# A change to a kernel

A Trainium2 kernel in Tile for eight cores. Each change is traced through the code before it is run; then its result is given, and at the end why.

## The inputs

From the reference program:

~~~python
kernel_name = 'mk_macaron_d1_jaxref_r8_138754'
~~~

The reference program's inputs, by name, type and shape, before any split over the cores:

~~~text
L0_attn_x: bfloat16 [2, 1024, 128]
L0_attn_Wq: bfloat16 [128, 128]
L0_attn_bq: bfloat16 [128]
L0_attn_Wk: bfloat16 [128, 1024]
L0_attn_bk: bfloat16 [1024]
L0_attn_Wv: bfloat16 [128, 1024]
L0_attn_bv: bfloat16 [1024]
L0_attn_Wo: bfloat16 [1024, 128]
L0_attn_bo: bfloat16 [128]
L0_attn_Wc: bfloat16 [8, 64]
L0_ffn_group_centroids: bfloat16 [8, 128]
L0_ffn_expert_centroids: bfloat16 [32, 128]
L0_ffn_bias: bfloat16 [32]
L0_ffn_wg: bfloat16 [32, 128, 256]
L0_ffn_wu: bfloat16 [32, 128, 256]
L0_ffn_wd: bfloat16 [32, 256, 128]
L0_ffn_sg: bfloat16 [128, 256]
L0_ffn_su: bfloat16 [128, 256]
L0_ffn_sd: bfloat16 [256, 128]
~~~

## The kernel

This version passes the check below.

~~~python
import contextlib
import numpy as np
import concourse.bass as bass
from concourse import mybir
F32 = mybir.dt.float32
BF = mybir.dt.bfloat16
AF = mybir.ActivationFunctionType
OP = mybir.AluOpType
AX = mybir.AxisListType
R8 = ("core_a", "core_b", "hbm")
GROUPS = [list(range(8))]
E, G, H, D = 32, 8, 256, 128
CAP = 320
def input_shard_spec():
    return {
        "L0_attn_x": (None, R8, None),
        "L0_attn_Wq": (None, R8),
        "L0_attn_bq": (R8,),
        "L0_attn_Wk": (None, R8),
        "L0_attn_Wv": (None, R8),
    }
def kernel(tc, ins, outs):
    nc = tc.nc
    st = contextlib.ExitStack()
    with st:
        st.enter_context(tc.manual_schedule(engines={mybir.EngineType.PE, mybir.EngineType.DVE}))
        clock = [0.0]
        chains = []
        def spawn(gen, delay=0.0):
            chains.append([clock[0] + delay, gen])
        nested = [False]
        def tick(dt):
            clock[0] += dt
            if nested[0]:
                return
            nested[0] = True
            due = [c for c in chains if c[0] <= clock[0]]
            for c in due:
                with tc.high_priority():
                    lat = next(c[1], None)
                if lat is None:
                    chains.remove(c)
                else:
                    c[0] = clock[0] + lat
            nested[0] = False
        def drain(gen):
            if nested[0]:
                for _ in gen:
                    pass
                chains[:] = [c for c in chains if c[1] is not gen]
            while any(c[1] is gen for c in chains):
                tick(0.25)
        cst = st.enter_context(tc.sbuf_pool(name="cst", bufs=1))
        sb = st.enter_context(tc.sbuf_pool(name="sb", bufs=1))
        ps = st.enter_context(tc.psum_pool(name="ps", bufs=1))
        dram = st.enter_context(tc.tile_pool(name="dram", bufs=3, space=bass.MemoryType.DRAM))
        def psA(name, shape=(128, 512), dt=F32):
            return ps.tile(list(shape), dt, name=name, tag="A", bufs=6)
        def psX(name, shape, dt=F32):
            return ps.tile(list(shape), dt, name=name, tag="X", bufs=2)
        def after(dmas, mm):
            for d in dmas:
                tc.add_manual_dep(d.ins, mm.ins.name, mybir.DependencyInfo(
                    mybir.DependencyClass.Sync, mybir.DependencyReason.DATA), reason="pace the weight loads")
        x_bf = cst.tile([128, 2, D], BF, name="x_bf")
        cent_bf = cst.tile([G + E, D], BF, name="cent_bf")
        sgu = cst.tile([128, 2, H], BF, name="sgu")
        bias_bf = cst.tile([128, E], BF, name="bias_bf")
        nc.sync.dma_start(out=x_bf[:], in_=ins["L0_attn_x"].rearrange("b p d -> p b d"))
        nc.scalar.dma_start(out=cent_bf[0:G, :], in_=ins["L0_ffn_group_centroids"][:, :])
        nc.sync.dma_start(out=cent_bf[G:, :], in_=ins["L0_ffn_expert_centroids"][:, :])
        nc.scalar.dma_start(out=bias_bf[:], in_=ins["L0_ffn_bias"][:].unsqueeze(0).broadcast_to([128, E]))
        nc.sync.dma_start(out=sgu[:, 0, :], in_=ins["L0_ffn_sg"][:, :])
        nc.sync.dma_start(out=sgu[:, 1, :], in_=ins["L0_ffn_su"][:, :])
        wg = cst.tile([128, E, H], BF, name="wg")
        wu = cst.tile([128, E, H], BF, name="wu")
        wd = cst.tile([128, E, 2, D], BF, name="wd")
        sd = cst.tile([128, 2, D], BF, name="sd")
        warm = cst.tile([128, 512], BF, name="warm")
        nc.vector.memset(warm[:], 0.0)
        dum = cst.tile([128, 1], F32, name="dum")
        nc.vector.memset(dum[:], 0.0)
        nc.scalar.activation(out=dum[:], in_=dum[:], func=AF.Silu)
        pwm = psA("pwm")
        def warmup(n):
            for _ in range(n):
                nc.tensor.matmul(pwm[:], lhsT=warm[:, 0:128], rhs=warm[:], start=True, stop=True)
        def wload(c0, c1):
            a = nc.sync.dma_start(out=wg[:, c0:c1, :], in_=ins["L0_ffn_wg"][c0:c1].rearrange("e d h -> d e h"))
            b = nc.sync.dma_start(out=wu[:, c0:c1, :], in_=ins["L0_ffn_wu"][c0:c1].rearrange("e d h -> d e h"))
            return [a, b]
        def wdload(c0, c1):
            return [nc.sync.dma_start(
                out=wd[:, c0:c1, :, :], in_=ins["L0_ffn_wd"][c0:c1].rearrange("e (p j) d -> p e j d", j=2))]
        wload(0, 2)
        wload(2, 4)
        wload(4, 8)
        nc.sync.dma_start(out=sd[:], in_=ins["L0_ffn_sd"].rearrange("(p j) d -> p j d", j=2))
        wload(8, 12)
        wload(12, 16)
        wload(16, 20)
        tab = np.zeros((8, 8, 128), np.float32)
        for r in range(8):
            tab[r, :r, :] = 1.0
        tabd = nc.inline_tensor(tab)
        rmask = cst.tile([8, 128], F32, name="rmask")
        pid = nc.sync.partition_id()
        nc.sync.dma_start(out=rmask[:], in_=tabd[bass.ds(pid, 1), :, :].rearrange("o k m -> (o k) m"))
        idb = cst.tile([128, 128], BF, name="idb")
        idf = cst.tile([128, 128], F32, name="idf")
        for t in (idb, idf):
            nc.gpsimd.memset(t[:], 0.0)
            nc.gpsimd.affine_select(out=t[:], in_=t[:], compare_op=OP.not_equal, fill=1.0, base=0,
                                    pattern=[[-1, 128]], channel_multiplier=1)
        cpow = cst.tile([128, 2], F32, name="cpow")
        nc.vector.memset(cpow[:], -0.5)
        ones_bf = cst.tile([128, 128], BF, name="ones_bf")
        nc.vector.memset(ones_bf[:], 1.0)
        ones8 = cst.tile([8, 128], F32, name="ones8")
        nc.vector.memset(ones8[:], 1.0)
        tri = cst.tile([128, 128], BF, name="tri")
        x0 = sb.tile([128, 2, D], F32, name="x0")
        def ln_stats(xt, bs, nm):
            n = len(bs)
            s6 = sb.tile([128, n, 6], F32, name="s6" + nm)
            mv = sb.tile([128, n, 2], F32, name="mv" + nm)
            rstd = sb.tile([128, n], F32, name="rstd" + nm)
            ve = sb.tile([128, n], F32, name="ve" + nm)
            for k, b in enumerate(bs):
                nc.vector.bn_stats(out=s6[:, k, :], in_=xt[:, b, :])
            for k, b in enumerate(bs):
                nc.vector.bn_aggr(out=mv[:, k, :], in_=s6[:, k, :])
            nc.vector.tensor_scalar(out=ve[:], in0=mv[:, :, 1], scalar1=1e-5, scalar2=None, op0=OP.add)
            nc.gpsimd.tensor_tensor(out=rstd[:], in0=ve[:], in1=cpow[:, 0:n], op=OP.pow)
            return mv, rstd
        ch = cst.tile([128, G + E], BF, name="ch")
        cl = cst.tile([128, G + E], BF, name="cl")
        def centroids():
            n = G + E
            c6 = sb.tile([n, 6], F32, name="c6")
            cmv = sb.tile([n, 2], F32, name="cmv")
            cn = sb.tile([n, D], F32, name="cn")
            css = sb.tile([n, 1], F32, name="css")
            crn = sb.tile([n, 1], F32, name="crn")
            nc.vector.bn_stats(out=c6[:], in_=cent_bf[:])
            nc.vector.bn_aggr(out=cmv[:], in_=c6[:])
            nc.vector.scalar_tensor_tensor(out=css[:], in0=cmv[:, 0:1], scalar=cmv[:, 0:1], in1=cmv[:, 1:2], op0=OP.mult, op1=OP.add)
            nc.vector.tensor_scalar(out=css[:], in0=css[:], scalar1=float(D), scalar2=1e-24, op0=OP.mult, op1=OP.max)
            nc.gpsimd.tensor_tensor(out=crn[:], in0=css[:], in1=cpow[0:n, 0:1], op=OP.pow)
            yield
            nc.vector.tensor_scalar(out=cn[:], in0=cent_bf[:], scalar1=cmv[:, 0:1], scalar2=crn[:], op0=OP.subtract, op1=OP.mult)
            pc = psA("pc", [128, n])
            nc.tensor.transpose(pc[:], cn[:], idf[0:n, 0:n])
            nc.scalar.copy(out=ch[:], in_=pc[:])
            nc.vector.tensor_tensor(out=cl[:], in0=pc[:], in1=ch[:], op=OP.subtract)
        class Moe:
            def __init__(self, xt, bs, nm, n_early, n_pe, chunks, prior=None, src=None):
                self.n_pe, self.chunks = n_pe, chunks
                self.xt, self.bs, self.nm, self.n_early, self.prior = xt, bs, nm, n_early, prior
                self.src = xt if src is None else src
                self.n = len(bs)
                self.slow = 1.0
                self.ngated = 0
                self.W = 128 * self.n
                self.misc = psA
                self.acc = {}
                self.nacc = {b: 0 for b in bs}
            def stats(self):
                nm, n, W, xt = self.nm, self.n, self.W, self.src
                self.mv, self.rstd = ln_stats(xt, self.bs, nm)
                if xt is x_bf:
                    pr = psA("pr" + nm, [128, n, 128], BF)
                    for k, b in enumerate(self.bs):
                        nc.tensor.transpose(pr[:, k, :], xt[:, b, :], idb[:])
                    self.sT = [sb.tile([128, W], BF, name="xr" + nm)]
                    nc.scalar.copy(out=self.sT[0][:], in_=pr[:].rearrange("p k t -> p (k t)"))
            def normed(self):
                nm, n, W, xt, mv, rstd = self.nm, self.n, self.W, self.src, self.mv, self.rstd
                raw = xt is x_bf
                dt = BF if raw else F32
                xh = sb.tile([128, n, D], dt, name="xh" + nm)
                for k, b in enumerate(self.bs):
                    nc.vector.tensor_scalar(out=xh[:, k, :], in0=xt[:, b, :], scalar1=mv[:, k, 0:1],
                                            scalar2=rstd[:, k:k + 1], op0=OP.subtract, op1=OP.mult)
                self.xh = xh
            def turned(self):
                nm, n, W, xh = self.nm, self.n, self.W, self.xh
                raw = self.src is x_bf
                dt = BF if raw else F32
                ident = idb if raw else idf
                self.xT = sb.tile([128, W], BF, name="xT" + nm)
                pT = psA("pT" + nm, [128, n, 128], dt)
                for k in range(n):
                    nc.tensor.transpose(pT[:, k, :], xh[:, k, :], ident[:])
                pTf = pT[:].rearrange("p k t -> p (k t)")
                nc.scalar.copy(out=self.xT[:], in_=pTf)
                if not raw:
                    xTl = sb.tile([128, W], BF, name="xTl" + nm)
                    nc.vector.tensor_tensor(out=xTl[:], in0=pTf, in1=self.xT[:], op=OP.subtract)
                    self.sT = [self.xT, xTl]
            def inverse(self):
                nm, n, mv, rstd = self.nm, self.n, self.mv, self.rstd
                raw = self.src is x_bf
                n2 = sb.tile([128, n], F32, name="n2" + nm)
                self.inv = sb.tile([128, n], F32, name="inv" + nm)
                nc.vector.tensor_tensor(out=n2[:], in0=rstd[:], in1=rstd[:], op=OP.mult)
                nc.vector.scalar_tensor_tensor(out=n2[:], in0=n2[:], scalar=float(D), in1=mv[:, :, 1], op0=OP.mult, op1=OP.mult)
                nc.vector.tensor_scalar(out=n2[:], in0=n2[:], scalar1=1e-24, scalar2=None, op0=OP.max)
                nc.gpsimd.tensor_tensor(out=self.inv[:], in0=n2[:], in1=cpow[:, 0:n], op=OP.pow)
                if raw:
                    nc.gpsimd.tensor_tensor(out=self.inv[:], in0=self.inv[:], in1=rstd[:], op=OP.mult)
            def scores(self):
                nm, n = self.nm, self.n
                psc = self.misc("psc" + nm, [128, n, G + E])
                for k in range(n):
                    pairs = [(self.sT[0], ch), (self.sT[0], cl)] + [(t, ch) for t in self.sT[1:]]
                    for q, (t, c) in enumerate(pairs):
                        nc.tensor.matmul(psc[:, k, :], lhsT=t[:, k * 128:(k + 1) * 128], rhs=c[:],
                                         start=(q == 0), stop=(q == len(pairs) - 1))
                self.psc = psc
            def select(self):
                nm, n, sc = self.nm, self.n, self.psc
                t8 = sb.tile([128, n, 8], F32, name="t8" + nm)
                pen = sb.tile([128, n, G], F32, name="pen" + nm)
                bp = sb.tile([128, n, E], F32, name="bp" + nm)
                mk = sb.tile([128, n, E], F32, name="mk" + nm)
                e8 = sb.tile([128, n, 8], F32, name="e8" + nm)
                msk = sb.tile([128, n, E], BF, name="msk" + nm)
                self.msk = msk
                for k in range(n):
                    nc.vector.max(out=t8[:, k, :], in_=sc[:, k, 0:G])
                for k in range(n):
                    nc.vector.tensor_scalar(out=pen[:, k, :], in0=sc[:, k, 0:G], scalar1=t8[:, k, 3:4], scalar2=-1e9,
                                            op0=OP.is_lt, op1=OP.mult)
                for k in range(n):
                    nc.vector.tensor_tensor(
                        out=bp[:, k, :].rearrange("p (g q) -> p g q", q=4),
                        in0=bias_bf[:].rearrange("p (g q) -> p g q", q=4),
                        in1=pen[:, k, :].unsqueeze(2).broadcast_to([128, G, 4]), op=OP.add)
                for k in range(n):
                    nc.vector.scalar_tensor_tensor(out=mk[:, k, :], in0=sc[:, k, G:], scalar=self.inv[:, k:k + 1],
                                                   in1=bp[:, k, :], op0=OP.mult, op1=OP.add)
                for k in range(n):
                    nc.vector.max(out=e8[:, k, :], in_=mk[:, k, :])
                for k in range(n):
                    nc.vector.tensor_scalar(out=msk[:, k, :], in0=mk[:, k, :], scalar1=e8[:, k, 3:4], scalar2=None, op0=OP.is_ge)
                self.mk, self.e8 = mk, e8
            def count(self):
                nm, n, msk, mk, e8 = self.nm, self.n, self.msk, self.mk, self.e8
                pct = self.misc("pct" + nm, [1, n * E])
                mm = nc.tensor.matmul(pct[:], lhsT=ones_bf[:, 0:1], rhs=msk[:].rearrange("p k e -> p (k e)"), start=True, stop=True)
                if self is A:
                    after(wdload(12, 16) + wdload(0, 4), mm)
                cnt = sb.tile([1, n * E], F32, name="cnt" + nm)
                self.cnts = sb.tile([8, n * E], F32, name="cnts" + nm)
                nc.vector.tensor_copy(out=cnt[:], in_=pct[:])
                with tc.collective(replica_groups=GROUPS, shared_outs=[self.cnts[:]], sems=1) as cc:
                    (recv,) = cc.sems
                    inc = cc.remote_dma_broadcast_einops(self.cnts[:], cnt[:], remote_sem=recv, repeat="R p f -> S (R p) f")
                    cc.wait_inc(recv, inc, acquire=[self.cnts[:]])
                nb = sb.tile([128, n], F32, name="nb" + nm)
                nc.gpsimd.tensor_scalar(out=nb[:], in0=e8[:, :, 0], scalar1=-0.5, scalar2=None, op0=OP.mult)
                th = sb.tile([128, n, E], F32, name="th" + nm)
                for k in range(n):
                    nc.scalar.activation(out=th[:, k, :], in_=mk[:, k, :], func=AF.Tanh, scale=0.5, bias=nb[:, k:k + 1])
                om = sb.tile([128, n, E], F32, name="om" + nm)
                self.exs = sb.tile([128, n, E], F32, name="exs" + nm)
                nc.gpsimd.tensor_scalar(out=om[:], in0=th[:], scalar1=-1.0, scalar2=1.0, op0=OP.mult, op1=OP.add)
                nc.gpsimd.tensor_scalar(out=th[:], in0=th[:], scalar1=1.0, scalar2=None, op0=OP.add)
                yield 1.4
                nc.vector.reciprocal(out=om[:], in_=om[:])
                nc.gpsimd.tensor_tensor(out=th[:], in0=th[:], in1=om[:], op=OP.mult)
                nc.gpsimd.tensor_tensor(out=self.exs[:], in0=th[:], in1=msk[:], op=OP.mult)
                yield 1.0
                self.den = sb.tile([128, n], F32, name="den" + nm)
                nc.vector.tensor_reduce(out=self.den[:], in_=self.exs[:], axis=AX.X, op=OP.add)
                nc.vector.reciprocal(out=self.den[:], in_=self.den[:])
            def position(self):
                nm, n, W = self.nm, self.n, self.W
                pos = self.misc("pos" + nm, [128, n, E])
                for k, b in enumerate(self.bs):
                    mms = [(tri[:], self.msk[:, k, :]), (rmask[:], self.cnts[:, k * E:(k + 1) * E])]
                    if b == 1:
                        first = self.cnts[:, 0:E] if n == 2 else self.prior.cnts[:, 0:E]
                        mms.append((ones8[:], first))
                    for q, (l, r) in enumerate(mms):
                        self.pos_mm = nc.tensor.matmul(pos[:, k, :], lhsT=l, rhs=r, start=(q == 0), stop=(q == len(mms) - 1))
                self.pos = pos
                if self is A:
                    after(wdload(16, 20) + wdload(4, 8) + wdload(8, 12), self.pos_mm)
            def weigh(self):
                nm, n, pos = self.nm, self.n, self.pos
                fl = lambda t: t[:].rearrange("p k e -> p (k e)")
                den = self.den
                gk = sb.tile([128, n, E], F32, name="gk" + nm)
                gate = sb.tile([128, n, E], BF, name="gate" + nm)
                nc.vector.scalar_tensor_tensor(out=fl(gk), in0=fl(pos), scalar=float(CAP), in1=fl(self.exs), op0=OP.is_lt, op1=OP.mult)
                nc.vector.tensor_tensor(out=gate[:], in0=gk[:], in1=den[:].unsqueeze(2).broadcast_to([128, n, E]), op=OP.mult)
                self.gate = gate
            def gates(self):
                nm, n, W, gate = self.nm, self.n, self.W, self.gate
                e0, nk = self.n_early, self.n_pe
                self.gb = sb.tile([128, E, W], BF, name="gb" + nm, tag="gb%d" % n, bufs=3 - n)
                per = 512 // W
                for e in range(e0, e0 + nk, per):
                    pg = psA("pgb", [128, per, W])
                    for k in range(per):
                        for t in range(n):
                            nc.tensor.matmul(pg[:, k, t * 128:(t + 1) * 128],
                                             lhsT=gate[:, t, e + k:e + k + 1].broadcast_to([128, 128]), rhs=idb[:], start=True, stop=True)
                    nc.scalar.copy(out=self.gb[:, e:e + per, :], in_=pg[:])
                pgt = self.misc("pgt" + nm, [E, n, 128], BF)
                for k in range(n):
                    nc.tensor.transpose(pgt[:, k, :], gate[:, k, :], idb[:])
                gT = sb.tile([E, W], BF, name="gT" + nm)
                nc.vector.tensor_copy(out=gT[:], in_=pgt[:].rearrange("e k t -> e (k t)"))
                gd = dram.tile([E, W], BF, name="gd" + nm)
                nc.sync.dma_start(out=gd[:], in_=gT[:])
                reads = []
                for c, step in self.chunks:
                    reads.append(nc.sync.dma_start(out=self.gb[:, c:c + step, :],
                                      in_=gd[c:c + step, :].unsqueeze(0).broadcast_to([128, step, W])))
                if self is A:
                    after(wload(22, 24) + wdload(20, 24) + wload(24, 28) + wdload(24, 28)
                          + wload(28, 32) + wdload(28, 32), reads[0])
            def up(self, es, c0, c1, evac_u=False):
                w = c1 - c0
                m = len(es)
                N = m * 2 * w
                pgt = psA("pg")
                put = psA("pu")
                pg = pgt[:, 0:N].rearrange("p (e j t) -> p e j t", e=m, j=2)
                pu = put[:, 0:N].rearrange("p (e j t) -> p e j t", e=m, j=2)
                gated = es[0] is not None and es[0] >= self.n_early
                xg = None
                if gated:
                    xg = sb.tile([128, m, w], BF, name="xg", bufs=6)
                    e0 = es[0]
                    eng = nc.vector if self.ngated < 2 else nc.gpsimd
                    self.ngated += 1
                    eng.tensor_tensor(out=xg[:], in0=self.xT[:, c0:c1].unsqueeze(1).broadcast_to([128, m, w]),
                                            in1=self.gb[:, e0:e0 + m, c0:c1], op=OP.mult)
                for k, e in enumerate(es):
                    wv_ = (sgu[:, 0, :] if e is None else wg[:, e, :]).rearrange("p (q j) -> p j q", j=2)
                    for j in range(2):
                        nc.tensor.matmul(pg[:, k, j, :], lhsT=wv_[:, j, :], rhs=self.xT[:, c0:c1], start=True, stop=True)
                for k, e in enumerate(es):
                    wv_ = (sgu[:, 1, :] if e is None else wu[:, e, :]).rearrange("p (q j) -> p j q", j=2)
                    for j in range(2):
                        self.last = nc.tensor.matmul(pu[:, k, j, :], lhsT=wv_[:, j, :],
                                                     rhs=(xg[:, k, :] if gated else self.xT[:, c0:c1]), start=True, stop=True)
                def post():
                    s = sb.tile([128, 512], BF, name="s", bufs=4)
                    nc.scalar.activation(out=s[:, 0:N], in_=pgt[:, 0:N], func=AF.Silu)
                    if es[0] is None or gated:
                        h = sb.tile([128, 512], BF, name="h", bufs=6)
                    else:
                        h = sb.tile([128, 512], BF, name="hraw", bufs=20)
                    uin = put
                    if evac_u:
                        uin = sb.tile([128, 512], BF, name="u", bufs=4)
                        nc.scalar.copy(out=uin[:, 0:N], in_=put[:, 0:N])
                    nc.vector.tensor_tensor(out=h[:, 0:N], in0=s[:, 0:N], in1=uin[:, 0:N], op=OP.mult)
                    return h[:, 0:N].rearrange("p (e j t) -> p e j t", e=m, j=2)
                return post
            def gate_h(self, es, h, c0, c1):
                w = c1 - c0
                m = len(es)
                if True:
                    hg = sb.tile([128, m, 2, w], BF, name="hg", bufs=4)
                    for k, e in enumerate(es):
                        nc.vector.tensor_tensor(out=hg[:, k], in0=h[:, k],
                                                in1=self.gb[:, e, c0:c1].unsqueeze(1).broadcast_to([128, 2, w]), op=OP.mult)
                    return hg
            def down(self, es, h, c0, c1):
                w = c1 - c0
                for k, e in enumerate(es):
                    for j in range(2):
                        wj = sd[:, j, :] if e is None else wd[:, e, j, :]
                        for t in range(w // 128):
                            b = self.bs[c0 // 128 + t]
                            if b not in self.acc:
                                self.acc[b] = psX("acc" + self.nm, [128, 128])
                            n = self.nacc[b]
                            mm = nc.tensor.matmul(self.acc[b][:], lhsT=h[:, k, j, t * 128:(t + 1) * 128], rhs=wj,
                                             start=(n == 0), stop=(n == 2 * (E + 1) - 1))
                            self.nacc[b] += 1
                            self.last = mm
            def finish(self, b, xo):
                nc.vector.scalar_tensor_tensor(out=xo, in0=self.acc[b][:], scalar=0.5, in1=self.xt[:, b, :], op0=OP.mult, op1=OP.add)
            def chain(self):
                slow = self.slow
                self.stats()
                yield 1.1 * slow
                self.normed()
                yield 0.25 * slow
                self.turned()
                self.inverse()
                yield 0.6 * slow
                yield from self.routing()
            def routing(self):
                self.scores()
                yield 0.2
                self.select()
                yield 1.6 * self.slow
                yield from self.count()
                yield 1.2 * self.slow
                self.position()
                yield 0.25
                self.weigh()
                yield 0.4
                self.gates()
        x1 = sb.tile([128, 2, D], F32, name="x1")
        NA = 12
        NJ = 20
        A = Moe(x0, [0, 1], "a", n_early=NA, n_pe=8, chunks=[(0, 4), (4, 8), (20, 4), (24, 8)], src=x_bf)
        class Stream:
            def __init__(self):
                self.wait, self.acts, self.nu = [], [], 0
            def act(self, lag):
                while len(self.wait) > lag:
                    M, es, post, c0, c1, keep = self.wait.pop(0)
                    h = post()
                    if keep is not None:
                        keep(es, h)
                    else:
                        self.acts.append((M, es, h, c0, c1))
            def downs(self, lag):
                while len(self.acts) > lag:
                    M, es, h, c0, c1 = self.acts.pop(0)
                    M.down(es, h, c0, c1)
                    for b in M.bs:
                        if M.nacc.get(b) == 2 * (E + 1):
                            del M.nacc[b]
                            M.done(b)
                    tick(0.26 if len(es) * (c1 - c0) > 128 else 0.13)
            def unit(self, M, es, c0, c1, keep=None, dt=0.53):
                self.nu += 1
                post = M.up(es, c0, c1, evac_u=(self.nu % 2 == 0))
                self.wait.append((M, es, post, c0, c1, keep))
                tick(dt)
                self.act(1)
            def early(self, M, lst, n, c0, c1):
                for _ in range(min(n, len(lst))):
                    es, h = lst.pop(0)
                    self.acts.append((M, es, M.gate_h(es, h, c0, c1), c0, c1))
            def flush(self):
                self.act(0)
                yield 0.9
                while self.acts:
                    self.downs(len(self.acts) - 1)
                    yield 0.1
        warmup(18)
        A.stats()
        cen = centroids()
        next(cen)
        warmup(4)
        A.normed()
        A.turned()
        for _ in cen:
            pass
        A.inverse()
        nc.gpsimd.tensor_copy(out=x0[:], in_=x_bf[:])
        nc.gpsimd.affine_select(out=tri[:], in_=ones_bf[:], compare_op=OP.is_gt, fill=0.0, base=0,
                                pattern=[[1, 128]], channel_multiplier=-1)
        S = Stream()
        early = [[], []]
        def keep_a(es, h):
            for b in range(2):
                early[b].append((es, h[:, :, :, b * 128:(b + 1) * 128]))
        S.unit(A, [None], 0, 256)
        spawn(A.routing())
        tick(0)
        for e in range(NA):
            S.unit(A, [e], 0, 256, keep=keep_a, dt=0.7)
            if e == 7:
                after(wload(20, 22), A.last)
        while not hasattr(A, "gb"):
            tick(0.25)
        for e in range(NA, NJ):
            S.unit(A, [e], 0, 256)
            if e >= NA + 2:
                for b in range(2):
                    S.early(A, early[b], 1, b * 128, (b + 1) * 128)
            S.downs(4)
        wk = cst.tile([128, 128], BF, name="wk")
        wv = cst.tile([128, 128], BF, name="wv")
        wq = cst.tile([128, 16], BF, name="wq")
        bq = cst.tile([128, 2], BF, name="bq")
        wo = cst.tile([128, 8, D], BF, name="wo")
        bvT = cst.tile([128, 8], BF, name="bvT")
        bo = cst.tile([1, D], BF, name="bo")
        wcbd = cst.tile([128, 128], BF, name="wcbd")
        kw = cst.tile([128, 128], BF, name="kw")
        wqp = cst.tile([128, 2, 128], BF, name="wqp")
        bqp = cst.tile([128, 2], F32, name="bqp")
        kb = cst.tile([128, 1], F32, name="kb")
        bob = cst.tile([128, D], F32, name="bob")
        vsb = cst.tile([128, 16, 2, 65], BF, name="vsb")
        onef = cst.tile([1, 128], F32, name="onef")
        nc.gpsimd.memset(wcbd[:], 0.0)
        nc.gpsimd.memset(bq[:], 0.0)
        def attn_loads(mm):
            def ld(**kw):
                after([nc.sync.dma_start(**kw)], mm)
            with nc.allow_non_contiguous_dma(reason="small weights"):
                ld(out=wk[:], in_=ins["L0_attn_Wk"][:, :])
                ld(out=wv[:], in_=ins["L0_attn_Wv"][:, :])
                ld(out=wq[:], in_=ins["L0_attn_Wq"][:, :])
                ld(out=wo[:], in_=ins["L0_attn_Wo"].rearrange("(r k) d -> k r d", k=128))
                ld(out=bvT[:], in_=ins["L0_attn_bv"].rearrange("(r k) -> k r", k=128))
                ld(out=bo[:], in_=ins["L0_attn_bo"][:].unsqueeze(0))
                for h in range(2):
                    ld(out=wcbd[64 * h:64 * h + 64, 32 * h:32 * h + 8], in_=ins["L0_attn_Wc"].rearrange("d l -> l d"))
                    ld(out=bq[32 * h:32 * h + 8, h:h + 1], in_=ins["L0_attn_bq"][8 * h:8 * h + 8].unsqueeze(1))
        def attn_setup():
            nc.gpsimd.memset(wqp[:], 0.0)
            nc.gpsimd.memset(vsb[:, :, :, 64:65], 1.0)
            nc.gpsimd.memset(kb[:], 0.0)
            nc.gpsimd.memset(onef[:], 1.0)
            for h in range(2):
                nc.gpsimd.tensor_copy(out=wqp[:, h, 32 * h:32 * h + 8], in_=wq[:, 8 * h:8 * h + 8])
            nc.gpsimd.tensor_copy(out=bqp[:], in_=bq[:])
            pw = psA("pw", [128, 128], BF)
            nc.tensor.transpose(pw[:], wk[:], idb[:])
            wkT = sb.tile([128, 128], BF, name="wkT")
            nc.scalar.copy(out=wkT[:], in_=pw[:])
            yield 0.6
            pk = psA("pk", [128, 128])
            nc.tensor.matmul(pk[:], lhsT=wkT[:], rhs=wcbd[:], start=True, stop=True)
            nc.scalar.copy(out=kw[:], in_=pk[:])
            yield 0.3
            pb = psA("pb", [1, 128])
            for r in range(8):
                nc.tensor.matmul(pb[:], lhsT=bvT[:, r:r + 1], rhs=wo[:, r, :], start=(r == 0), stop=(r == 7))
            br = sb.tile([1, 128], F32, name="br")
            nc.vector.tensor_tensor(out=br[:], in0=pb[:], in1=bo[:], op=OP.add)
            yield 0.6
            pbb = psA("pbb", [128, 128])
            nc.tensor.matmul(pbb[:], lhsT=onef[:], rhs=br[:], start=True, stop=True)
            nc.scalar.copy(out=bob[:], in_=pbb[:])
        hT = [cst.tile([128, 128], BF, name=f"hT{b}") for b in range(2)]
        hA = [cst.tile([128, 8, 128], BF, name=f"hA{b}") for b in range(2)]
        x1b = sb.tile([128, 2, D], F32, name="x1b")
        def gather_h(b):
            A.finish(b, x1[:, b, :])
            mv, rstd = ln_stats(x1, [b], f"h{b}")
            yield 1.9
            xh = sb.tile([128, D], BF, name="xhb", bufs=2)
            nc.vector.tensor_scalar(out=xh[:], in0=x1[:, b, :], scalar1=mv[:, 0, 0:1],
                                    scalar2=rstd[:, 0:1], op0=OP.subtract, op1=OP.mult)
            yield 0.25
            pT = psA("pTb", [128, 128], BF)
            nc.tensor.transpose(pT[:], xh[:], idb[:])
            nc.vector.tensor_copy(out=hT[b][:], in_=pT[:])
            with tc.collective(replica_groups=GROUPS, shared_outs=[hA[b][:]], sems=1) as cc:
                (recv,) = cc.sems
                inc = cc.remote_dma_broadcast_einops(hA[b][:], hT[b][:], remote_sem=recv, repeat="R p f -> S p R f")
                cc.wait_inc(recv, inc, acquire=[hA[b][:]])
        gather = [gather_h(b) for b in range(2)]
        A.done = lambda b: spawn(gather[b])
        attn_loads(A.last)
        for b in range(2):
            c0, c1 = b * 128, (b + 1) * 128
            for e in range(NJ, E, 2):
                S.unit(A, [e, e + 1], c0, c1)
                S.early(A, early[b], 2 if e == NJ + 2 else 1, c0, c1)
                S.downs(3)
                if b == 1 and e == NJ + 4:
                    spawn(attn_setup())
            S.early(A, early[b], 99, c0, c1)
        qm = [cst.tile([128, 8, 2, 128], BF, name=f"qm{b}") for b in range(2)]
        kt = [cst.tile([128, 1024], BF, name=f"kt{b}") for b in range(2)]
        yT = [cst.tile([128, 1024], BF, name=f"yT{b}") for b in range(2)]
        yTr = [cst.tile([128, 8, 128], BF, name=f"yTr{b}") for b in range(2)]
        def proj(b, c):
            hf = hA[b][:].rearrange("p r t -> p (r t)")
            cs = slice(c * 512, (c + 1) * 512)
            for h in range(2):
                pq = psA("pq")
                nc.tensor.matmul(pq[:], lhsT=wqp[:, h, :], rhs=hf[:, cs], start=True, stop=True)
                qo = qm[b][:, c * 4:c * 4 + 4, h, :]
                qi = pq[:].rearrange("p (i t) -> p i t", i=4)
                if h == 0 and b == 0 and c == 0:
                    nc.scalar.activation(out=qo, in_=qi, func=AF.Identity, bias=bqp[:, h:h + 1])
                else:
                    nc.vector.tensor_scalar(out=qo, in0=qi, scalar1=bqp[:, h:h + 1], scalar2=None, op0=OP.add)
                yield 0.5
            pkk = psA("pkk")
            nc.tensor.matmul(pkk[:], lhsT=kw[:], rhs=hf[:, cs], start=True, stop=True)
            if b == 0 and c == 0:
                nc.scalar.activation(out=kt[b][:, cs], in_=pkk[:], func=AF.Identity, bias=kb[:])
            else:
                nc.vector.tensor_scalar(out=kt[b][:, cs], in0=pkk[:], scalar1=kb[:], scalar2=None, op0=OP.add)
            yield 0.5
            pv = psA("pv", [128, 4, 2, 64])
            for jj in range(4):
                j8 = c * 4 + jj
                nc.tensor.matmul(pv[:, jj, :, :].rearrange("p h l -> p (h l)"), lhsT=hf[:, j8 * 128:(j8 + 1) * 128],
                                 rhs=wv[:], start=True, stop=True)
            nc.vector.tensor_copy(out=vsb[:, b * 8 + c * 4:b * 8 + c * 4 + 4, :, 0:64], in_=pv[:])
        def attend(b, then, mids):
            blocks = [(i, j) for i in range(8) for j in range(i + 1)]
            where = {}
            todo = [0, 2, 4, 6]
            late = []
            def finish(i):
                while len(late) >= 2:
                    drain(late[0])
                if i == 2:
                    while fl in [c[1] for c in chains] or S.acts:
                        tick(0.1)
                    tick(0.1)
                pyx = psX("py", [128, 512])
                py = pyx[:, 0:260].rearrange("p (g c) -> p g c", g=4)
                for k in range(2):
                    for h in range(2):
                        for j in range(i + k + 1):
                            pt, q = where[i + k, j]
                            nc.tensor.matmul(py[:, 2 * k + h, :], lhsT=pt[:, q, h, :], rhs=vsb[:, b * 8 + j, h, :],
                                             start=(j == 0), stop=(j == i + k))
                rs = sb.tile([128, 4], F32, name="rs", bufs=3)
                nc.vector.reciprocal(out=rs[:], in_=py[:, :, 64])
                ys = sb.tile([128, 4, 64], BF, name="ys", bufs=3)
                nc.vector.tensor_tensor(out=ys[:], in0=py[:, :, 0:64], in1=rs[:].unsqueeze(2).broadcast_to([128, 4, 64]), op=OP.mult)
                def turn():
                    pyt = pyx[:, 264:392].bitcast(BF)
                    for k in range(2):
                        nc.tensor.transpose(pyt[:, k * 128:(k + 1) * 128], ys[:, 2 * k:2 * k + 2, :].rearrange("p h l -> p (h l)"), idb[:])
                    nc.vector.tensor_copy(out=yT[b][:, i * 128:(i + 2) * 128], in_=pyt)
                    late.pop(0)
                    if i == 6:
                        spawn(then)
                        yield 0
                    yield from ()
                late.append(turn())
                spawn(late[-1], 1.1)
                tick(0.18 * (i + 2))
            nch = len(blocks) // 2
            LAG = 4
            for c in range(nch + LAG):
                if c < nch:
                    blk = blocks[c * 2:(c + 1) * 2]
                    pS = psA("pS", [128, 2, 256])
                    pt = sb.tile([128, 2, 2, 128], BF, name="pt", bufs=16)
                    for q, (i, j) in enumerate(blk):
                        where[i, j] = (pt, q)
                        nc.tensor.matmul(pS[:, q, :], lhsT=kt[b][:, j * 128:(j + 1) * 128],
                                         rhs=qm[b][:, i, :, :].rearrange("p h t -> p (h t)"), start=True, stop=True)
                    nc.scalar.activation(out=pt[:].rearrange("p n h t -> p n (h t)"), in_=pS[:], func=AF.Exp, scale=0.125)
                    for q, (i, j) in enumerate(blk):
                        if i == j:
                            nc.gpsimd.affine_select(out=pt[:, q, :, :], in_=pt[:, q, :, :], compare_op=OP.is_ge, fill=0.0,
                                                    base=0, pattern=[[0, 2], [1, 128]], channel_multiplier=-1)
                    tick(0.27)
                if c in mids:
                    mids[c]()
                done = (c - LAG + 1) * 2
                while todo and (todo[0] + 2) * (todo[0] + 3) // 2 <= done:
                    finish(todo.pop(0))
        def exchange_y(b):
            with tc.collective(replica_groups=GROUPS, shared_outs=[yTr[b][:]], sems=1) as cc:
                (recv,) = cc.sems
                inc = cc.remote_dma_broadcast_einops(yTr[b][:], yT[b][:].rearrange("p (s f) -> p s f", s=8), remote_sem=recv,
                                                     rearrange="R p S f -> S p R f")
                cc.wait_inc(recv, inc, acquire=[yTr[b][:]])
        x2 = sb.tile([128, 2, D], F32, name="x2")
        def out_proj(b):
            pa = psA("pao", [128, 128])
            for r in range(8):
                nc.tensor.matmul(pa[:], lhsT=yTr[b][:, r, :], rhs=wo[:, r, :], start=(r == 0), stop=(r == 7))
            return pa
        x3 = sb.tile([128, 2, D], BF, name="x3")
        xall = [cst.tile([128, 8, 128], BF, name=f"xall{b}") for b in range(2)]
        NE = [16, 16]
        CH = [(24, 4), (0, 4), (28, 4), (4, 4), (8, 8)]
        C = [Moe(x2, [0], "c", n_early=NE[0], n_pe=8, chunks=CH)]
        C[0].slow = 1.2
        C.append(Moe(x2, [1], "d", n_early=NE[1], n_pe=8, chunks=CH, prior=C[0]))
        C[1].slow = 1.5
        def prep(b):
            exchange_y(b)
            nc.gpsimd.tensor_tensor(out=x1b[:, b, :], in0=x1[:, b, :], in1=bob[:], op=OP.add)
            yield 2.6
            pa = out_proj(b)
            yield 0.5
            nc.vector.tensor_tensor(out=x2[:, b, :], in0=pa[:], in1=x1b[:, b, :], op=OP.add)
            yield from C[b].chain()
        def second():
            yield from proj(0, 1)
            while gather[1] in [c[1] for c in chains] or S.acts:
                yield 0.5
            yield 2.6
            yield from proj(1, 0)
            yield from proj(1, 1)
        prep0, prep1 = prep(0), prep(1)
        drain(gather[0])
        fl = S.flush()
        spawn(fl)
        tick(0)
        nc.scalar.activation(out=dum[:], in_=dum[:], func=AF.Exp)
        for _ in proj(0, 0):
            pass
        sec = second()
        spawn(sec)
        attend(0, prep0, {})
        drain(sec)
        attend(1, prep1, {})
        def emit_out(b):
            with tc.collective(replica_groups=GROUPS, shared_outs=[xall[b][:]], sems=1) as cc:
                (recv,) = cc.sems
                inc = cc.remote_dma_broadcast_einops(xall[b][:], x3[:, b, :], remote_sem=recv, repeat="R p f -> S p R f")
                cc.wait_inc(recv, inc, acquire=[xall[b][:]])
            nc.sync.dma_start(out=outs[0][b].rearrange("(r p) d -> p r d", r=8), in_=xall[b][:])
        for M, b in ((C[0], 0), (C[1], 1)):
            M.done = lambda b, M=M: (M.finish(b, x3[:, b, :]), emit_out(b))
        nc_early = [[], []]
        for b in range(2):
            M = C[b]
            while not hasattr(M, "mk"):
                tick(0.25)
            lst = nc_early[b]
            keep = lambda es, h, lst=lst: lst.append((es, h))
            S.unit(M, [None], 0, 128)
            for e in range(0, M.n_early, 2):
                S.unit(M, [e, e + 1], 0, 128, keep=keep)
                S.downs(max(0, 2 - e // 2))
            while not hasattr(M, "gb"):
                tick(0.25)
            for e in range(M.n_early, E, 2):
                S.unit(M, [e, e + 1], 0, 128)
                if e >= M.n_early + 6:
                    S.early(M, lst, 1 if e < M.n_early + 10 else 2, 0, 128)
                S.downs(3)
            while lst:
                S.early(M, lst, 1, 0, 128)
                S.downs(3)
        for _ in S.flush():
            pass
~~~

## The check

Each version is built for the chip and then run in the instruction-level simulator with its race detector on. The run must end, and the outputs must be finite and agree with the reference within bounds. A version can fail by a data race, a semaphore race, a deadlock, NaN or inf, wrong values, a read of memory that it has not written, or a refusal by the build. The simulator fills memory that was never written with NaN and refuses most reads of bytes that still belong to an earlier tile. Tile gives a tile its slot at its first write; tiles of one tag take their slots in the order in which the code first writes them, while other ready work may be reordered; a deadlock over slots is found when the kernel is built.

## Change 1, to the kernel above

~~~diff
--- before.py
+++ after.py
@@ -498,6 +498,8 @@
         bob = cst.tile([128, D], F32, name="bob")
         vsb = cst.tile([128, 16, 2, 65], BF, name="vsb")
         onef = cst.tile([1, 128], F32, name="onef")
+        onec = cst.tile([128, 1], F32, name="onec")
+        nc.gpsimd.memset(onec[:], 1.0)
         nc.gpsimd.memset(wcbd[:], 0.0)
         nc.gpsimd.memset(bq[:], 0.0)
         def attn_loads(mm):
@@ -599,6 +601,51 @@
                 nc.tensor.matmul(pv[:, jj, :, :].rearrange("p h l -> p (h l)"), lhsT=hf[:, j8 * 128:(j8 + 1) * 128],
                                  rhs=wv[:], start=True, stop=True)
             nc.vector.tensor_copy(out=vsb[:, b * 8 + c * 4:b * 8 + c * 4 + 4, :, 0:64], in_=pv[:])
+        rsall = [cst.tile([128, 16], F32, name=f"rsall{b}") for b in range(2)]
+        def guard(b):
+            cl = sb.tile([128, 16], F32, name=f"cl{b}")
+            ok = sb.tile([128, 1], F32, name=f"ok{b}")
+            nok = sb.tile([1, 1], mybir.dt.int32, name=f"nok{b}")
+            nc.vector.tensor_scalar(out=cl[:], in0=rsall[b][:], scalar1=1e-30, scalar2=1e20, op0=OP.max, op1=OP.min)
+            nc.vector.scalar_tensor_tensor(out=cl[:], in0=cl[:], scalar=1.0, in1=rsall[b][:], op0=OP.mult, op1=OP.is_equal,
+                                           accum_out=ok[:])
+            yield 0.4
+            bank = psA("pn")
+            pn = bank[0:1, 511:512]
+            nc.tensor.matmul(pn, lhsT=ok[:], rhs=onec[:], start=True, stop=True)
+            nc.vector.tensor_copy(out=nok[:], in_=pn)
+            yield 0.4
+            rv = nc.values_load(nok[0:1, 0:1])
+            with tc.If(rv < 2048):
+                attend_max(b, bank)
+        def attend_max(b, bank):
+            pS, pT, pym, pyt = bank[:, 0:128], bank[:, 128:192].bitcast(BF), bank[:, 192:257], bank[:, 260:324].bitcast(BF)
+            for i in range(8):
+                n = (i + 1) * 128
+                ym = sb.tile([128, 2, 64], BF, name="ym")
+                for h in range(2):
+                    sS = sb.tile([128, 1024], F32, name="sS")
+                    for c in range(0, n, 128):
+                        nc.tensor.matmul(pS, lhsT=qm[b][:, i, h, :], rhs=kt[b][:, c:c + 128], start=True, stop=True)
+                        nc.vector.tensor_copy(out=sS[:, c:c + 128], in_=pS)
+                    nc.gpsimd.affine_select(out=sS[:, n - 128:n], in_=sS[:, n - 128:n], compare_op=OP.is_ge, fill=-3e38, base=0,
+                                            pattern=[[-1, 128]], channel_multiplier=1)
+                    mx = sb.tile([128, 1], F32, name="mx")
+                    sm = sb.tile([128, 1], F32, name="sm")
+                    nc.vector.tensor_reduce(out=mx[:], in_=sS[:, 0:n], axis=AX.X, op=OP.max)
+                    nc.vector.tensor_scalar(out=sS[:, 0:n], in0=sS[:, 0:n], scalar1=mx[:], scalar2=None, op0=OP.subtract)
+                    pm = sb.tile([128, 1024], BF, name="pm")
+                    nc.scalar.activation(out=pm[:, 0:n], in_=sS[:, 0:n], func=AF.Exp, scale=0.125)
+                    ptm = sb.tile([128, 8, 128], BF, name="ptm")
+                    for j in range(i + 1):
+                        nc.tensor.transpose(pT, pm[:, j * 128:(j + 1) * 128], idb[:])
+                        nc.vector.tensor_copy(out=ptm[:, j, :], in_=pT)
+                    for j in range(i + 1):
+                        nc.tensor.matmul(pym, lhsT=ptm[:, j, :], rhs=vsb[:, b * 8 + j, h, :], start=(j == 0), stop=(j == i))
+                    nc.vector.reciprocal(out=sm[:], in_=pym[:, 64:65])
+                    nc.vector.tensor_scalar(out=ym[:, h, :], in0=pym[:, 0:64], scalar1=sm[:], scalar2=None, op0=OP.mult)
+                nc.tensor.transpose(pyt, ym[:].rearrange("p h l -> p (h l)"), idb[:])
+                nc.vector.tensor_copy(out=yT[b][:, i * 128:(i + 1) * 128], in_=pyt)
         def attend(b, then, mids):
             blocks = [(i, j) for i in range(8) for j in range(i + 1)]
             where = {}
@@ -619,10 +666,10 @@
                             pt, q = where[i + k, j]
                             nc.tensor.matmul(py[:, 2 * k + h, :], lhsT=pt[:, q, h, :], rhs=vsb[:, b * 8 + j, h, :],
                                              start=(j == 0), stop=(j == i + k))
-                rs = sb.tile([128, 4], F32, name="rs", bufs=3)
-                nc.vector.reciprocal(out=rs[:], in_=py[:, :, 64])
+                rs = rsall[b][:, 2 * i:2 * i + 4]
+                nc.vector.reciprocal(out=rs, in_=py[:, :, 64])
                 ys = sb.tile([128, 4, 64], BF, name="ys", bufs=3)
-                nc.vector.tensor_tensor(out=ys[:], in0=py[:, :, 0:64], in1=rs[:].unsqueeze(2).broadcast_to([128, 4, 64]), op=OP.mult)
+                nc.vector.tensor_tensor(out=ys[:], in0=py[:, :, 0:64], in1=rs.unsqueeze(2).broadcast_to([128, 4, 64]), op=OP.mult)
                 def turn():
                     pyt = pyx[:, 264:392].bitcast(BF)
                     for k in range(2):
@@ -630,6 +677,7 @@
                     nc.vector.tensor_copy(out=yT[b][:, i * 128:(i + 2) * 128], in_=pyt)
                     late.pop(0)
                     if i == 6:
+                        yield from guard(b)
                         spawn(then)
                         yield 0
                     yield from ()
~~~

### Trace

1. The diff, in order.
 - `onec` [128,1] F32 in `cst`, memset to 1.0 on GpSimd.
 - `rsall[b]`, two [128,16] F32 tiles in `cst`.
 - `guard(b)`: `cl`, `ok`, `nok` in `sb`; one tag-A bank `pn`; a register load; a `tc.If`.
 - `attend_max(b, bank)`: `ym`, `sS`, `mx`, `sm`, `pm`, `ptm` in `sb`, one slot each; four column ranges of that bank; writes `yT[b]`.
 - `finish`: `rs` becomes a slice of `rsall[b]`; the three-slot tag `rs` goes.
 - `turn`: `yield from guard(b)` before `spawn(then)` when `i == 6`.

2. Is every column of `rsall` written before the guard reads it? `rs = rsall[b][:, 2 * i:2 * i + 4]` runs for `todo = [0, 2, 4, 6]`: columns 0:4, 4:8, 8:12, 12:16. The guard starts in the turn of i=6, spawned after `finish(6)` has traced its reciprocal. All 16 columns are written, on 128 partitions. `reciprocal(out=rs, in_=py[:, :, 64])` is [128,4] on both sides. Each column is written once per b, so dropping the rotation creates no reuse hazard. This closes.

3. Does SBUF still hold it? Each tile is rounded up to 32 bytes per partition.
 - `cst` before: weights wg, wu, wd 49152; tiles from x_bf to bias 1856; sd, warm, dum, rmask 2080; idb to tri 1824; ch, cl 192; wk to bo 2912; wcbd to bob 1600; vsb, onef 4672; hT, hA 4608; qm 8192; kt, yT, yTr, xall 16384. Sum 93472.
 - `sb` before: x0, x1, x1b, x2, x3 4608; statistics 672; centroids 640; Moe a 4672; Moe c and d 5312; gb 32768; xg 3072; s 4096; h 6144; hraw 20480; u 4096; hg 4096; wkT, br, xhb 1280; rs 96; ys 1536; pt 16384. Sum 109952.
 - New: onec 32, rsall 128, cl 128, ok 64, nok 64, ym 256, sS 4096, mx 32, sm 32, pm 2048, ptm 2048, total 8928, less rs 96.
 - Total 93472 + 109952 + 8832 = 212256 bytes. The Trainium skill's SBUF page gives about 208 KiB usable, 212992 bytes. The margin is a few hundred bytes: it fits, though narrowly, since the page's figure is approximate.

4. Are the guard's operands legal? The clamp reads and writes SBUF F32. `scalar_tensor_tensor` has `cl` and `rsall[b]`, both starting at partition 0, so the Vector page's quadrant hang does not apply. `out=cl` is the same range as `in0`, element for element. The multiply by 1.0 is exact, so `is_equal` gives 1 when a reciprocal lies in [1e-30, 1e20]. `ok` is F32; read as a sum, it is 16 per healthy row.
 The reduction operator of `accum_out` is not printed. If it were not a sum, `rv` would differ and the branch might be taken; step 8 covers that path.

5. The count: `matmul(pn, lhsT=ok[:], rhs=onec[:])` contracts 128 partitions, M=1, N=1, into `bank[0:1, 511:512]`, bytes 2044 to 2048 of the bank, inside one bank. Result 128 × 16 = 2048, exact. `tensor_copy` to int32 writes SBUF, so the PSUM write-dtype rule is not involved. `onec` is written by GpSimd in setup, and Tile orders the matmul after it. `rv < 2048` is false on ordinary data.

6. Can the held bank deadlock tag A, with six slots and PE and DVE in code order? `bank` is first written after the first `yield 0.4` and is held over the second one, until the If.
 - b=0: each chunk of `attend(1)` allocates one `pS` and ticks 0.27. Two chunks pass 0.4, so about two later tiles come before the If. During `drain(sec)`, the first three steps of `proj` each allocate one tile and yield 0.5; the last allocates `pv` without a yield.
 - b=1: the turn falls due 1.1 after `finish(6)`. The main code is then in `while not hasattr(M, "mk"): tick(0.25)`, or in units, each allocating `pg` and `pu` and ticking 0.53. One unit brings the If due.
 A pending unit holds two banks and a routing chain one. A request needs `pn`'s slot before the If only when the other five are all held; two to five later allocations are traced. The block itself asks for no further bank: `attend_max` works in `bank`. No cycle is found.

7. Does the generator flow hold? `late.pop(0)` runs before the guard, so `finish` never drains a turn that waits in it. `attend` may return while the guard is still in `chains`; `b`, `ys` and `pyx` are closure values of that call. After the guard, `spawn(then)` starts `prep`, whose first act is `exchange_y(b)`. The broadcast therefore follows any `yT[b]` write of the If in traced order, and Tile sees both accesses. The final `while not hasattr(M, "mk")` keeps ticking until the chain gets there. The wait `while fl in ...` concerns only `i == 2`.

8. If the branch were taken, would it be right?
 - `pS` is columns 0:128, `pT` 128:192 as BF (128 values), `pym` 192:257 (65 columns), `pyt` 260:324 as BF. They are disjoint.
 - By the PSUM page a starting matmul clears the written bits of the whole bank in its quadrants. Only `pym` accumulates, for j=0..i, and no other start falls inside that group: all `pT` transposes precede it. Cleared bits leave data intact.
 - Trips: i=0 has n=128, one score block, one transpose. i=3 has n=512, four of each. i=7 has n=1024, filling `sS`, `pm` and `ptm` exactly.
 - The mask keeps p − c ≥ 0 on the diagonal block, with p the query; `qm` is stationary, so queries are partitions. The row maximum is subtracted, so the exponent is at most 0 and the sum at least about 1. `vsb` column 64 holds ones.
 - PE writes and DVE reads alternate in one bank; Tile serializes a same-bank pair of engines. The branch yields the same attention, so an unexpected count costs time rather than values.

9. Does the If itself lose order? `values_load(nok[0:1, 0:1])` reads a tile that DVE writes before it. The language schedules the block as one unit and generates its semaphores. It contains no collective and no yield, so a core that skips it owes its peers no signal. How `manual_schedule` treats a conditional is not printed, so no fault can be rested on it.

10. Weighing. No race, unwritten read or slot cycle was found, and both branch outcomes give the same attention. The riskiest new access is the held bank `pn` across `yield 0.4`, closed by `attend_max(b, bank)`, which reuses it. The least certain item is space: 212256 of about 212992 bytes. The forecast is a pass; a build refusal is the nearest alternative.

Verdict before the run: it passes the check (chance of passing: 64 in 100).

### Result

The version passed the check.

## Why change 1 passed

A near version deadlocked:

~~~text
concourse.bass_interp.DeadlockException: Deadlock detected!
Tile pSm_2338 (needed by I-2335, BassTileConditionalBlock from kernel.py::618) is waiting for a slot of tag 'A' of pool 'ps' (bufs=6); only 1 of that tag's slots is held (by pu_2319), but this control-flow block can't start until as many are free as its body uses.
If the tiles on a line above must be live at the same time, raise bufs= for their tag or give some of them another tag.
Core 0, ins I-3013, InstTensorTensor from kernel.py::363 deadlocked waiting for instruction I-2335, BassTileConditionalBlock from kernel.py::618 to start in instruction I-3013
[cut]
~~~

From that version to this one:

~~~diff
--- before.py
+++ after.py
@@ -611,12 +611,14 @@
                                            accum_out=ok[:])
             yield 0.4
-            pn = psA("pn", [1, 1])
-            nc.tensor.matmul(pn[:], lhsT=ok[:], rhs=onec[:], start=True, stop=True)
-            nc.vector.tensor_copy(out=nok[:], in_=pn[:])
+            bank = psA("pn")
+            pn = bank[0:1, 511:512]
+            nc.tensor.matmul(pn, lhsT=ok[:], rhs=onec[:], start=True, stop=True)
+            nc.vector.tensor_copy(out=nok[:], in_=pn)
             yield 0.4
             rv = nc.values_load(nok[0:1, 0:1])
             with tc.If(rv < 2048):
-                attend_max(b)
-        def attend_max(b):
+                attend_max(b, bank)
+        def attend_max(b, bank):
+            pS, pT, pym, pyt = bank[:, 0:128], bank[:, 128:192].bitcast(BF), bank[:, 192:257], bank[:, 260:324].bitcast(BF)
             for i in range(8):
                 n = (i + 1) * 128
@@ -624,9 +626,7 @@
                 for h in range(2):
                     sS = sb.tile([128, 1024], F32, name="sS")
-                    for c in range(0, n, 512):
-                        w = min(512, n - c)
-                        pS = psA("pSm")
-                        nc.tensor.matmul(pS[:, 0:w], lhsT=qm[b][:, i, h, :], rhs=kt[b][:, c:c + w], start=True, stop=True)
-                        nc.vector.tensor_copy(out=sS[:, c:c + w], in_=pS[:, 0:w])
+                    for c in range(0, n, 128):
+                        nc.tensor.matmul(pS, lhsT=qm[b][:, i, h, :], rhs=kt[b][:, c:c + 128], start=True, stop=True)
+                        nc.vector.tensor_copy(out=sS[:, c:c + 128], in_=pS)
                     nc.gpsimd.affine_select(out=sS[:, n - 128:n], in_=sS[:, n - 128:n], compare_op=OP.is_ge, fill=-3e38, base=0,
                                             pattern=[[-1, 128]], channel_multiplier=1)
@@ -637,16 +637,14 @@
                     pm = sb.tile([128, 1024], BF, name="pm")
                     nc.scalar.activation(out=pm[:, 0:n], in_=sS[:, 0:n], func=AF.Exp, scale=0.125)
-                    pym = psX("pym", [128, 65])
+                    ptm = sb.tile([128, 8, 128], BF, name="ptm")
                     for j in range(i + 1):
-                        pT = psA("pTm", [128, 128], BF)
-                        nc.tensor.transpose(pT[:], pm[:, j * 128:(j + 1) * 128], idb[:])
-                        ptm = sb.tile([128, 128], BF, name="ptm", bufs=2)
-                        nc.vector.tensor_copy(out=ptm[:], in_=pT[:])
-                        nc.tensor.matmul(pym[:], lhsT=ptm[:], rhs=vsb[:, b * 8 + j, h, :], start=(j == 0), stop=(j == i))
+                        nc.tensor.transpose(pT, pm[:, j * 128:(j + 1) * 128], idb[:])
+                        nc.vector.tensor_copy(out=ptm[:, j, :], in_=pT)
+                    for j in range(i + 1):
+                        nc.tensor.matmul(pym, lhsT=ptm[:, j, :], rhs=vsb[:, b * 8 + j, h, :], start=(j == 0), stop=(j == i))
                     nc.vector.reciprocal(out=sm[:], in_=pym[:, 64:65])
                     nc.vector.tensor_scalar(out=ym[:, h, :], in0=pym[:, 0:64], scalar1=sm[:], scalar2=None, op0=OP.mult)
-                pyt = psX("pytm", [128, 128], BF)
-                nc.tensor.transpose(pyt[:], ym[:].rearrange("p h l -> p (h l)"), idb[:])
-                nc.vector.tensor_copy(out=yT[b][:, i * 128:(i + 1) * 128], in_=pyt[:])
+                nc.tensor.transpose(pyt, ym[:].rearrange("p h l -> p (h l)"), idb[:])
+                nc.vector.tensor_copy(out=yT[b][:, i * 128:(i + 1) * 128], in_=pyt)
         def attend(b, then, mids):
             blocks = [(i, j) for i in range(8) for j in range(i + 1)]
~~~

The riskiest place is the `tc.If` that the guard traces in the middle of other chains while tag `A` rotates six slots and PE and DVE follow code order. `bank = psA("pn")` is first written before the block, by `nc.tensor.matmul(pn, lhsT=ok[:], rhs=onec[:], start=True, stop=True)`. `attend_max(b, bank)` then works only in column ranges of that bank, so the block asks for no PSUM slot of its own.

The near version's body called `psA("pSm")`, `psA("pTm")`, `psX("pym", [128, 65])` and `psX("pytm", [128, 128], BF)`. Its message gives the deciding rule: the block "can't start until as many are free as its body uses". The tile `pSm_2338` waited although only one of the six slots of tag `A` was held, by `pu_2319`, so the body must have needed all six. I-3013, an `InstTensorTensor`, was waiting for the block I-2335. Its line, `kernel.py::363`, is the product in `post()`, whose `uin` is `put` in every unit that does not copy it out first: a `pu` bank traced before the block is read by a DVE instruction traced after it, and DVE follows code order. The block waited for the bank and the bank's reader waited for the block.

With the bank taken outside, a `pu` held across the block no longer matters. The column ranges are disjoint, and the only accumulating group, `pym`, has no other start inside it.

On a chip. No chip run of this version is shown, and a pass in the simulator leaves that open.

The trace in hindsight. The forecast was right. Step 6 decided it with "The block itself asks for no further bank". It did not have the rule in the message, that a block waits for as many free slots as its body uses, and reasoned instead about later allocations reaching `pn`'s slot; its count of two to five was an estimate. One detail of step 6 is false: for b=1 the turn does not fall due in the wait for `mk` or in a unit, because `finish(6)` itself ends in `tick(0.18 * (i + 2))`, which is 1.44 and passes the 1.1; only the guard's later steps, with the bank and the If, are traced there. The other steps hold. Recounted: step 5's 128 × 16 = 2048, bytes 2044 to 2048, and step 3's 93472 + 109952 + 8832 = 212256 agree. The pass settles the doubts about space, `accum_out` being accepted, and the If under `manual_schedule`. Whether the arm's values are right is not run as far as the result shows. Steps 4 and 9 rested on details not printed.

To carry over. When a conditional block is traced between chains that share a rotating PSUM tag, check whether its body takes slots of that tag and whether a tile traced before the block is read only after it; a bank taken before the block and reused inside it avoids that wait.
